# A change to a kernel

A Trainium2 kernel in raw Bass. Each change is traced through the code before it is run; then its result is given, and at the end why.

## The kernel

This version passes the check below. Parts that the changes do not touch are left out, as marked.

~~~python
from contextlib import ExitStack
import numpy as np
import concourse.bass as bass
from concourse import mybir
F32 = mybir.dt.float32
F32R = mybir.dt.float32r
F16 = mybir.dt.float16
BF16 = mybir.dt.bfloat16
I32 = mybir.dt.int32
ALU = mybir.AluOpType
ACT = mybir.ActivationFunctionType
AX = mybir.AxisListType
P = 128
HEAD = 32
HG = P // HEAD
CHUNK = 512
EPS = 1e-5
FILL = -1e9
def after(eng, semaphore, count):
    if not isinstance(count, int) or count > 0:
        eng.wait_ge(semaphore, count)
def build(nc, x, ctx, mask, g_xattn, g_ffn, w_q, w_kv, w_proj, b_proj, g_x, b_x, g_kv, b_kv,
          ln_gamma, ln_beta, fc1_q, fc1_scales, fc1_bias, fc2_q, fc2_scales, fc2_bias, out):
    B, S, D = x.shape
    KEYS = ctx.shape[1]
    F = fc1_q.shape[1]
    KB = D // P
    FB = F // P
    TT = CHUNK // P
    NCHUNK = B * S // CHUNK
    SCALE = HEAD ** -0.5
    assert B == 2 and KEYS == P and KB == HG and FB % 4 == 0 and NCHUNK % 2 == 0
# ... lines 33 to 42 left out
    with ExitStack() as whole:
        def sb(name, shape, dt, scope=whole):
            return scope.enter_context(nc.sbuf_tensor(name, shape, dt))
# ... lines 46 to 55 left out
        with ExitStack() as attn:
# ... lines 57 to 60 left out
            k_hi, k_lo = (ab(n, [P, B, KB, HG, KEYS], F32R) for n in ("k_hi", "k_lo"))
            v_parts = [ab(f"v{n}", [P, B, D], BF16) for n in range(3)]
            fill_col = ab("fill_col", [P, B], F32)
            minus_row = ab("minus_row", [P, HG, KEYS], F32R)
            ones16 = ab("ones16", [P, HEAD], BF16)
            bp_rows = ab("bp_rows", [P, D], F32)
            max_row = [ab(f"max_row{n}", [P, CHUNK], F32R) for n in range(2)]
# ... lines 68 to 70 left out
def setup(nc, env):
    g = env.get
    (ctx, mask, w_q, w_kv, w_proj, b_proj, ident, cols, gates, half_gate, expo, b2_rows, k_hi, k_lo, v_parts,
     fill_col, minus_row, ones16, bp_rows, max_row) = (g(n) for n in (
         "ctx", "mask", "w_q", "w_kv", "w_proj", "b_proj", "ident", "cols", "gates", "half_gate", "expo",
         "b2_rows", "k_hi", "k_lo", "v_parts", "fill_col", "minus_row", "ones16", "bp_rows", "max_row"))
    B, D, KB, FB, KEYS, TT = (g(n) for n in ("B", "D", "KB", "FB", "KEYS", "TT"))
# ... lines 78 to 80 left out
    with ExitStack() as scope:
        def sb(name, shape, dt):
            return scope.enter_context(nc.sbuf_tensor(name, shape, dt))
# ... lines 84 to 105 left out
        minus_f = sb("minus_f", [P, HG, KEYS], F32)
# ... lines 107 to 133 left out
        def _(act):
# ... lines 135 to 147 left out
            for k in range(KB):
                act.wait_ge(ctx_turned, k + 1)
                nc.scalar.activation(ctx_t[:, k, :], ps[k % 2][:, 0:B * KEYS], ACT.Identity,
                                     bias=bkv_c[:, k:k + 1], scale=gkv_c[:, k:k + 1]).then_inc(ctx_t_ready, 1)
# ... lines 152 to 154 left out
        def _(pool):
# ... lines 156 to 173 left out
            link(nc.gpsimd.affine_select(out=minus_f[:, :, :], in_=minus_f[:, :, :], compare_op=ALU.not_equal,
                                         fill=-1.0, base=0, pattern=[[-1, HG], [0, KEYS]], channel_multiplier=1))
            nc.gpsimd.tensor_copy(minus_row[:, :, :], minus_f[:, :, :])
            pool.wait_ge(act_step, 1)
            for k in range(KB):
                nc.gpsimd.tensor_tensor(g("wq_lo")[:, k, :], wq_raw[:, k, :], g("wq_hi")[:, k, :].bitcast(F32), ALU.subtract)
# ... lines 180 to 205 left out
        def _(dve):
# ... lines 207 to 210 left out
                dve.wait_ge(dve_step, done[0])
            nc.vector.memset(k_hi[:, :, :, :, :].bitcast(F32), 0.0)
            link(nc.vector.memset(k_lo[:, :, :, :, :].bitcast(F32), 0.0))
            dve.wait_ge(ctx_loaded, 16)
            for b in range(B):
                last = nc.vector.bn_stats(stats[:, b, :], ctx_sb[:, b, :])
            link(last)
            for b in range(B):
                last = nc.vector.bn_aggr(mean_var[:, b, :], stats[:, b, :])
            last.then_inc(ctx_stats, 1)
            dve.wait_ge(ctx_rstd, 1)
            for b in range(B):
                last = nc.vector.tensor_scalar(ctx_n[:, b, :], ctx_sb[:, b, :], mean_var[:, b, 0:1], rstd[:, b:b + 1],
                                               ALU.subtract, ALU.mult)
            last.then_inc(ctx_normed, 1)
            dve.wait_ge(vec_t, 1)
            nc.vector.tensor_copy(cols[:, :], ps_cols[:, 0:NV]).then_inc(cols_ready, 1)
            dve.wait_ge(mask_loaded, 16 * (1 + B))
            nc.vector.tensor_scalar(masked[:, :], mask_rows[:, :], 0.0, None, ALU.is_equal)
            link(nc.vector.tensor_scalar(valid[:, :], mask_rows[:, :], 0.0, None, ALU.not_equal))
            link(nc.vector.reduce_sum(n_valid[:, :], valid[:, :].rearrange("p (b k) -> p b k", b=B), AX.X))
            nc.vector.tensor_scalar(some_valid[:, :], n_valid[:, :], 1.0, None, ALU.min)
            link(nc.vector.tensor_scalar(divisor[:, :], n_valid[:, :], 1.0, None, ALU.max))
            link(nc.vector.reciprocal(inv_divisor[:, :], divisor[:, :]))
            link(nc.vector.tensor_scalar(fill_a[:, :], mask_col[:, :], 0.0, FILL, ALU.is_equal, ALU.mult))
            nc.vector.tensor_tensor(fill_col[:, :], fill_a[:, :], some_valid[:, :], ALU.mult)
            dve.wait_ge(tanh_ready, 2)
            dve.wait_ge(wp_loaded, 16)
            link(nc.vector.tensor_scalar(wp_raw[:, :, :], wp_raw[:, :, :], gates[:, 0:1], None, ALU.mult))
            link(nc.vector.tensor_copy(g("wp_hi")[:, :, :], wp_raw[:, :, :]))
            nc.vector.tensor_tensor(g("wp_lo")[:, :, :], wp_raw[:, :, :], g("wp_hi")[:, :, :].bitcast(F32), ALU.subtract)
            dve.wait_ge(bias_loaded, 32)
            nc.vector.tensor_scalar(bp_rows[:, :], bp_rows[:, :], gates[:, 0:1], None, ALU.mult)
            nc.vector.tensor_scalar(b2_rows[:, :], b2_rows[:, :], half_gate[:, :], None, ALU.mult)
            for m in range(KB):
                dve.wait_ge(k_done, m + 1)
                last = nc.vector.tensor_tensor(k_masked[:, m, :], ps_k[m][:, 0:B * KEYS], valid[:, :], ALU.mult)
            link(last)
            link(nc.vector.reduce_sum(k_sum[:, :, :], k_masked[:, :, :].rearrange("p m (b k) -> p m b k", b=B), AX.X))
            for b in range(B):
                last = nc.vector.tensor_scalar(k_mean[:, :, b], k_sum[:, :, b], inv_divisor[:, b:b + 1], None, ALU.mult)
            link(last)
            for m in range(KB):
                for b in range(B):
                    keys = slice(b * KEYS, (b + 1) * KEYS)
                    last = nc.vector.scalar_tensor_tensor(
                        out=k_full[:, m, b, :], in0=masked[:, keys], scalar=k_mean[:, m, b:b + 1],
                        in1=k_masked[:, m, keys], op0=ALU.mult, op1=ALU.add)
            link(last)
            for b in range(B):
                for j in range(HG):
                    at = slice(HEAD * j, HEAD * (j + 1))
                    last = nc.vector.tensor_copy(k_hi[at, b, :, j, :], k_full[at, :, b, :])
            link(last)
            for b in range(B):
                for j in range(HG):
                    at = slice(HEAD * j, HEAD * (j + 1))
                    nc.vector.tensor_tensor(k_lo[at, b, :, j, :], k_full[at, :, b, :], k_hi[at, b, :, j, :].bitcast(F32),
                                            ALU.subtract)
            for b in range(B):
                dve.wait_ge(v_done, b + 1)
                link(nc.vector.tensor_copy(v_parts[0][:, b, :], ps_v[b][:, :]))
                link(nc.vector.tensor_tensor(v_rest[:, b, :], ps_v[b][:, :], v_parts[0][:, b, :], ALU.subtract))
                link(nc.vector.tensor_copy(v_parts[1][:, b, :], v_rest[:, b, :]))
                nc.vector.tensor_tensor(v_parts[2][:, b, :], v_rest[:, b, :], v_parts[1][:, b, :], ALU.subtract)
def split_product(nc, out, stationary, moving):
    n = len(stationary)
    for k, ((s_hi, s_lo), (m_hi, m_lo)) in enumerate(zip(stationary, moving)):
        nc.tensor.matmul(out, s_hi, m_hi, start=(k == 0), stop=False)
        nc.tensor.matmul(out, s_hi, m_lo, start=False, stop=False)
        last = nc.tensor.matmul(out, s_lo, m_hi, start=False, stop=(k == n - 1))
    return last
def attention(nc, env):
    g = env.get
    eps, pause = g("eps"), g("pause")
    (wq_hi, wq_lo, wp_hi, wp_lo, k_hi, k_lo, v_parts, fill_col, minus_row, ones16, bp_rows, max_row, ident, expo,
     gx_c, bx_c, x_chunks, x_tiles, x1_tiles) = (g(n) for n in (
         "wq_hi", "wq_lo", "wp_hi", "wp_lo", "k_hi", "k_lo", "v_parts", "fill_col", "minus_row", "ones16", "bp_rows",
         "max_row", "ident", "expo", "gx_c", "bx_c", "x_chunks", "x_tiles", "x1_tiles"))
    B, D, KB, TT, KEYS, NCHUNK, SCALE = (g(n) for n in ("B", "D", "KB", "TT", "KEYS", "NCHUNK", "SCALE"))
# ... lines 291 to 297 stand in the diff
        def sem(name):
            return scope.enter_context(nc.semaphore(name))
        x_in = sb("x_in", [P, TT, D], F32)
        x_norm = sb("x_norm", [P, TT, D], F32)
        xt_f = [sb(f"xt_f{n}", [P, CHUNK], F32) for n in range(2)]
        xt_hi = [sb(f"xt_hi{n}", [P, KB, CHUNK], F32R) for n in range(2)]
        xt_lo = [sb(f"xt_lo{n}", [P, KB, CHUNK], F32R) for n in range(2)]
        q_f = [sb(f"q_f{n}", [P, CHUNK], F32) for n in range(2)]
# ... lines 306 to 312 stand in the diff
        o_f = [sb(f"o_f{n}", [P, CHUNK], F32) for n in range(2)]
        o_hi = [sb(f"o_hi{n}", [P, KB, CHUNK], F32R) for n in range(2)]
        o_lo = [sb(f"o_lo{n}", [P, KB, CHUNK], F32R) for n in range(2)]
        x_res = [sb(f"x_res{n}", [P, D], F32) for n in range(2)]
        x1_out = [sb(f"x1_out{n}", [P, D], F32) for n in range(2)]
        stats = sb("x_stats", [P, TT, 6], F32)
        mean_var = sb("x_mean_var", [P, TT, 2], F32)
        ln_a, ln_r1, ln_b, ln_c, ln_r2, ln_r = (sb(n, [P, TT], F32) for n in
                                                ("ln_a", "ln_r1", "ln_b", "ln_c", "ln_r2", "ln_r"))
        def psum(name):
            return scope.enter_context(nc.psum_tensor(name, [P, 512], F32))
        ps_max = [psum("ps_max0"), psum("ps_max1")]
        ps_s = [psum("ps_s0"), psum("ps_s1")]
        ps_o, ps_den = psum("ps_o"), psum("ps_den")
        ps_qm = psum("ps_qm")
        ps_xp = psum("ps_xp")
        x_loaded = sem("x_loaded")
        res_loaded = [sem("res_loaded0"), sem("res_loaded1")]
        x1_stored = [sem("x1_stored0"), sem("x1_stored1")]
        (stats_some, stats_ready, ln_step, rstd_ready, norm_ready, xt_turned, xt_f_ready, xt_hi_ready, xt_lo_ready,
         q_done, q_f_ready, q_hi_ready, q_lo_ready, max_done, max_taken, max_turned, max_row_ready, s_done,
         p_f_ready, p_hi_ready, p_lo_dve, p_lo_pool, pv_done, den_inv, o_f_ready, o_hi_ready, o_lo_ready,
         proj_done, x1_ready, res_biased) = (sem(n) for n in (
             "stats_some", "stats_ready", "ln_step", "rstd_ready", "norm_ready", "xt_turned", "xt_f_ready",
             "xt_hi_ready", "xt_lo_ready", "q_done", "q_f_ready", "q_hi_ready", "q_lo_ready", "max_done",
             "max_taken", "max_turned", "max_row_ready", "s_done", "p_f_ready", "p_hi_ready", "p_lo_dve",
             "p_lo_pool", "pv_done", "den_inv", "o_f_ready", "o_hi_ready", "o_lo_ready", "proj_done", "x1_ready",
             "res_biased"))
        def real(i, k, n):
            return not isinstance(i, int) or 0 <= PER * i + k < n
        def every_step(eng, step):
            for k in range(FIRST, PER):
                step(0, k)
            with eng.Fori(1, LOOPS - 1) as i:
                for k in range(PER):
                    step(i, k)
            for k in range(LAST - PER * (LOOPS - 1)):
                step(LOOPS - 1, k)
        block = scope.enter_context(nc.Block())
        @block.sync
        def _(sp):
            def load_x(i, c):
                if real(i, KB * c, UNITS):
                    n = 2 * i + c
                    source = x_chunks[c % 2, i + c // 2, :, :, :]
                    sp.lower_val(source.offset * 4)
                    after(sp, norm_ready, TT * n)
                    sp.dma_start(x_in[:, :, :], source).then_inc(x_loaded, 16)
            def step(i, k):
                if k % KB == 0:
                    load_x(i, k // KB + 2)
                tile = k - 4
                if real(i, tile, UNITS):
                    c, t = tile // KB, tile % KB
                    source = x_tiles[c % 2, i + c // 2, t, :, :]
                    sp.lower_val(source.offset * 4)
                    after(sp, x1_ready, PER * i + tile - 1)
                    sp.dma_start(x_res[t % 2][:, :], source).then_inc(res_loaded[t % 2], 16)
                tile = k - 5
                if real(i, tile, UNITS):
                    c, t = tile // KB, tile % KB
                    target = x1_tiles[c % 2, i + c // 2, t, :, :]
# ... lines 375 to 381 stand in the diff
        @block.tensor
        def _(pe):
            def queries(i, k):
                v, c, m = PER * i + k, (k // KB) % 2, k % KB
                after(pe, xt_hi_ready, KB * (v // KB + 1) if isinstance(i, int) else KB * (2 * i + k // KB + 1))
                after(pe, xt_lo_ready, KB * (v // KB + 1) if isinstance(i, int) else KB * (2 * i + k // KB + 1))
                after(pe, q_f_ready, v)
                after(pe, max_row_ready, v - 1)
# ... lines 390 to 399 stand in the diff
                                     start=True, stop=True).then_inc(max_done, 1)
            def turn_maxima(i, k):
                v = PER * i + k
                after(pe, max_taken, TT * (v + 1))
                after(pe, q_f_ready, v + 2 if real(i, k + 1, UNITS) else v + 1)
                after(pe, max_row_ready, v)
                for t in range(TT):
                    last = nc.tensor.transpose(ps_qm[0:HG, t * P:(t + 1) * P], maxima[k % 2][:, t, :], ident[:, :])
                last.then_inc(max_turned, 1)
            def scores(i, k, j):
                v, b, m = PER * i + k, (k // KB) % 2, k % KB
                if j == 0:
                    after(pe, q_lo_ready, v + 1)
                    after(pe, max_row_ready, v + 1)
                after(pe, p_hi_ready, HG * v + j - 1)
                to = ps_s[j % 2][:, :]
                nc.tensor.matmul(to, k_hi[:, b, m, j, :], q_hi[k % 4][:, :], start=True, stop=False)
                nc.tensor.matmul(to, k_hi[:, b, m, j, :], q_lo[k % 4][:, :], start=False, stop=False)
                nc.tensor.matmul(to, k_lo[:, b, m, j, :], q_hi[k % 4][:, :], start=False, stop=False)
                nc.tensor.matmul(to, minus_row[:, j, :], max_row[k % 2][:, :], start=False, stop=True).then_inc(s_done, 1)
            def weighted_values(i, k):
                v, b, m = PER * i + k, (k // KB) % 2, k % KB
                after(pe, p_hi_ready, HG * (v + 1))
                after(pe, p_lo_dve, (HG - 1) * (v + 1))
                after(pe, p_lo_pool, v + 1)
                after(pe, o_f_ready, v)
                terms = [(v_parts[0], p_hi), (v_parts[1], p_hi), (v_parts[2], p_hi), (v_parts[0], p_lo), (v_parts[1], p_lo)]
                for n, (part, probs) in enumerate(terms):
                    for j in range(HG):
                        h = HG * m + j
                        nc.tensor.matmul(ps_o[HEAD * j:HEAD * (j + 1), :], part[:, b, h * HEAD:(h + 1) * HEAD], probs[j][:, :],
                                         start=(n == 0), stop=(n == len(terms) - 1))
                for n, probs in enumerate((p_hi, p_lo)):
                    for j in range(HG):
# ... lines 434 to 446 stand in the diff
            def project(i, k):
                tile, c, t = PER * i + k, (k // KB) % 2, k % KB
                chunk = 2 * i + k // KB
# ... lines 450 to 457 stand in the diff
            def step(i, k):
# ... lines 459 to 481 stand in the diff
            def take_queries(i, k):
                v = PER * i + k
                after(act, q_done, v + 1)
                after(act, q_hi_ready, v - 1)
                after(act, q_lo_ready, v - 1)
                nc.scalar.activation(q_f[k % 2][:, :], ps_qm[:, :], ACT.Identity, scale=SCALE).then_inc(q_f_ready, 1)
# ... lines 488 to 504 stand in the diff
                nc.scalar.activation(xt_f[n % 2][:, :], ps_xp[:, :], ACT.Identity, bias=bx_c[:, n:n + 1],
                                     scale=gx_c[:, n:n + 1]).then_inc(xt_f_ready, 1)
            def take_maxima(i, k):
                v = PER * i + k
                after(act, max_turned, v + 1)
                after(act, s_done, HG * (v - 1))
                nc.scalar.copy(max_row[k % 2][0:HG, :], ps_qm[0:HG, :]).then_inc(max_row_ready, 1)
            def outputs_hi(i, k):
                v, c, m = PER * i + k, (k // KB) % 2, k % KB
                after(act, o_f_ready, v + 1)
                after(act, proj_done, KB * (2 * i + k // KB - 1))
                nc.scalar.copy(o_hi[c][:, m, :], o_f[k % 2][:, :]).then_inc(o_hi_ready, 1)
# ... lines 517 to 536 stand in the diff
            def queries_hi(i, k):
                v = PER * i + k
                after(dve, q_f_ready, v + 1)
                after(dve, s_done, HG * (v - 3))
                nc.vector.tensor_copy(q_hi[k % 4][:, :], q_f[k % 2][:, :]).then_inc(q_hi_ready, 1)
            def take_max(i, k):
                v = PER * i + k
                after(dve, max_turned, v - 1)
                for t in range(TT):
# ... lines 546 to 555 stand in the diff
                nc.vector.tensor_tensor(o_f[k % 2][:, :], ps_o[:, :], inv_den[:, :], ALU.mult).then_inc(o_f_ready, 1)
            def probabilities_lo(i, k, j):
# ... lines 558 to 569 stand in the diff
                tile = PER * i + k
                after(dve, proj_done, tile + 1)
                after(dve, res_biased, tile + 1)
                if real(i, k - 2, UNITS):
                    after(dve, x1_stored[k % 2], 8 * (tile - k % 2))
                nc.vector.tensor_tensor(x1_out[k % 2][:, :], ps_xp[:, :], x_res[k % 2][:, :], ALU.add).then_inc(x1_ready, 1)
            def row_stats(i, c):
                if not real(i, KB * c, UNITS):
                    return
                chunk = 2 * i + c
                after(dve, x_loaded, 16 * (chunk + 1))
                for t in range(TT):
                    nc.vector.bn_stats(stats[:, t, :], x_in[:, t, :]).then_inc(stats_some, 1)
                after(dve, rstd_ready, chunk)
                after(dve, stats_some, TT * (chunk + 1))
                nc.vector.memset(pause[:, :], 0.0)
                for t in range(TT):
                    last = nc.vector.bn_aggr(mean_var[:, t, :], stats[:, t, :])
                last.then_inc(stats_ready, 1)
            def normalise_rows(i, c):
                if not real(i, KB * c, UNITS):
                    return
                chunk = 2 * i + c
                after(dve, rstd_ready, chunk + 1)
                after(dve, stats_ready, chunk + 1)
                after(dve, xt_turned, KB * chunk)
                for t in range(TT):
# ... lines 597 to 622 stand in the diff
        def _(pool):
            def queries_lo(i, k):
                v = PER * i + k
                after(pool, q_hi_ready, v + 1)
                after(pool, s_done, HG * (v - 3))
                nc.gpsimd.tensor_tensor(q_lo[k % 4][:, :], q_f[k % 2][:, :], q_hi[k % 4][:, :].bitcast(F32),
                                        ALU.subtract).then_inc(q_lo_ready, 1)
            def bias_residual(i, k):
                tile = PER * i + k
                after(pool, res_loaded[k % 2], 8 * (tile - k % 2) + 16)
                nc.gpsimd.tensor_tensor(x_res[k % 2][:, :], x_res[k % 2][:, :], bp_rows[:, :], ALU.add).then_inc(res_biased, 1)
            def outputs_lo(i, k):
                v, c, m = PER * i + k, (k // KB) % 2, k % KB
                after(pool, o_hi_ready, v + 1)
# ... lines 637 to 647 stand in the diff
            def probabilities_lo(i, k, j):
# ... lines 649 to 655 stand in the diff
                chunk = 2 * i + c
                after(pool, stats_ready, chunk + 1)
                after(pool, norm_ready, TT * chunk)
                var = mean_var[:, :, 1]
                nc.gpsimd.tensor_tensor(ln_a[:, :], var, eps[:, :], ALU.add).then_inc(ln_step, 1)
                after(pool, ln_step, 6 * chunk + 1)
                nc.gpsimd.tensor_tensor(ln_r1[:, :], ln_a[:, :], expo[:, 0, :], ALU.pow).then_inc(ln_step, 1)
                after(pool, ln_step, 6 * chunk + 2)
                nc.gpsimd.tensor_tensor(ln_b[:, :], var, ln_r1[:, :], ALU.mult).then_inc(ln_step, 1)
                after(pool, ln_step, 6 * chunk + 3)
                nc.gpsimd.tensor_tensor(ln_c[:, :], ln_b[:, :], ln_r1[:, :], ALU.mult).then_inc(ln_step, 1)
                after(pool, ln_step, 6 * chunk + 4)
                nc.gpsimd.tensor_tensor(ln_a[:, :], ln_c[:, :], eps[:, :], ALU.add).then_inc(ln_step, 1)
                after(pool, ln_step, 6 * chunk + 5)
                nc.gpsimd.tensor_tensor(ln_r2[:, :], ln_a[:, :], expo[:, 0, :], ALU.pow).then_inc(ln_step, 1)
                after(pool, ln_step, 6 * chunk + 6)
                nc.gpsimd.tensor_tensor(ln_r[:, :], ln_r1[:, :], ln_r2[:, :], ALU.mult).then_inc(rstd_ready, 1)
# ... lines 673 to 689 stand in the diff
    g = env.get
    eps, pause = g("eps"), g("pause")
    (gates, half_gate, expo, b2_rows, ident, lng_c, lnb_c, b1_c, x1_chunks, out_tiles, fc1_q, fc1_scales, fc2_q,
     fc2_scales) = (g(n) for n in (
         "gates", "half_gate", "expo", "b2_rows", "ident", "lng_c", "lnb_c", "b1_c", "x1_chunks", "out_tiles",
         "fc1_q", "fc1_scales", "fc2_q", "fc2_scales"))
    B, D, F, KB, FB, TT, NCHUNK = (g(n) for n in ("B", "D", "F", "KB", "FB", "TT", "NCHUNK"))
    LAG = 2
    PER = 2 * FB
    STEPS = NCHUNK * FB
    LOOPS = STEPS // PER
    with ExitStack() as scope:
        def sb(name, shape, dt):
            return scope.enter_context(nc.sbuf_tensor(name, shape, dt))
        def sem(name):
            return scope.enter_context(nc.semaphore(name))
        w1_hi, w1_lo = sb("w1_hi", [P, KB, F], F32R), sb("w1_lo", [P, KB, F], F32R)
        w2_hi, w2_lo = sb("w2_hi", [P, FB, D], F32R), sb("w2_lo", [P, FB, D], F32R)
        dequantise(nc, env, w1_hi, w1_lo, w2_hi, w2_lo)
        x1 = [sb(f"x1_{n}", [P, TT, D], F32) for n in range(2)]
        x1_norm = sb("x1_norm", [P, TT, D], F32)
        ht_f = [sb(f"ht_f{n}", [P, CHUNK], F32) for n in range(2)]
        ht_hi = [sb(f"ht_hi{n}", [P, KB, CHUNK], F32R) for n in range(2)]
        ht_lo = [sb(f"ht_lo{n}", [P, KB, CHUNK], F32R) for n in range(2)]
        y_f = [sb(f"y_f{n}", [P, CHUNK], F32) for n in range(2)]
        y_hi = [sb(f"y_hi{n}", [P, CHUNK], F32R) for n in range(4)]
        y_lo = [sb(f"y_lo{n}", [P, CHUNK], F32R) for n in range(4)]
        out_sb = [sb(f"out_sb{n}", [P, D], F32) for n in range(2)]
        stats = sb("y_stats", [P, TT, 6], F32)
        mean_var = sb("y_mean_var", [P, TT, 2], F32)
        ln_a, ln_r1, ln_b, ln_c, ln_r2, ln_s2, ln_r, u_scale = (
            sb(n, [P, TT], F32) for n in ("fa", "fr1", "fb", "fc", "fr2", "fs2", "fr", "u_scale"))
        def psum(name):
            return scope.enter_context(nc.psum_tensor(name, [P, 512], F32))
        ps_y = [psum("ps_y0"), psum("ps_y1")]
        ps_h = [psum("ps_h0"), psum("ps_h1")]
        ps_z = [psum(f"ps_z{t}") for t in range(TT)]
        x1_loaded = [sem("x1_loaded0"), sem("x1_loaded1")]
        out_stored = [sem("out_stored0"), sem("out_stored1")]
        (stats_some, stats_ready, ln_step, scales_ready, norm_ready, sum_ready, base_ready, h_turned, h_f_ready,
         h_hi_ready, h_lo_ready, y_done, y_f_ready, y_hi_ready, y_lo_ready, z_used, z_done, out_ready) = (
            sem(n) for n in ("f_stats_some", "f_stats_ready", "f_ln_step", "f_scales_ready", "f_norm_ready",
                             "sum_ready", "base_ready", "h_turned", "h_f_ready", "h_hi_ready", "h_lo_ready", "y_done",
                             "y_f_ready", "y_hi_ready", "y_lo_ready", "z_used", "z_done", "out_ready"))
        def every_step(eng, step):
            for k in range(-FB, PER):
                step(0, k)
            with eng.Fori(1, LOOPS - 1) as i:
                for k in range(PER):
                    step(i, k)
            for k in range(PER + LAG + 1):
                step(LOOPS - 1, k)
        def real(i, k):
            return not isinstance(i, int) or 0 <= PER * i + k < STEPS
        LOAD, STATS, SCALES, NORM, TURN, BASE = 3, 5, 6, 7, 10, 14
        EVACUATE = LAG
        block = scope.enter_context(nc.Block())
        @block.sync
        def _(sp):
            def step(i, k):
                c, f = k // FB, k % FB
                if f == LOAD and real(i, FB * (c + 1)):
                    chunk = 2 * i + c + 1
                    source = x1_chunks[(c + 1) % 2, i + (c + 1) // 2, :, :, :]
                    sp.lower_val(source.offset * 4)
                    after(sp, out_ready, TT * (chunk - 1))
                    sp.dma_start(x1[(c + 1) % 2][:, :, :], source)\
                        .then_inc(x1_loaded[(c + 1) % 2], 16)
                if f == EVACUATE and real(i, FB * (c - 1)):
                    for t in range(TT):
                        target = out_tiles[(c - 1) % 2, i + (c - 1) // 2, t, :, :]
                        sp.lower_val(target.offset * 4)
                        after(sp, out_ready, TT * (2 * i + c - 1) + t + 1)
                        sp.dma_start(target, out_sb[t % 2][:, :])\
                            .then_inc(out_stored[t % 2], 16)
            every_step(sp, step)
            for s in out_stored:
                sp.wait_ge(s, 16 * TT // 2 * NCHUNK)
        @block.tensor
        def _(pe):
            def hidden(i, k):
                s, c, f = PER * i + k, (k // FB) % 2, k % FB
# ... lines 772 to 778 left out
            def sums(i, k):
                s, f = PER * i + k, k % FB
# ... lines 781 to 791 left out
            def turn_h(i, c, n):
# ... lines 793 to 795 left out
                after(pe, norm_ready, TT * (chunk + 1))
# ... lines 797 to 809 left out
        def _(act):
            def step(i, k):
                if real(i, k):
                    s, f = PER * i + k, k % FB
# ... lines 814 to 816 left out
                    nc.scalar.activation(y_f[f % 2][:, :], ps_y[f % 2][:, :], ACT.Silu, bias=b1_c[:, f:f + 1]).then_inc(y_f_ready, 1)
                if TURN <= k % FB < TURN + KB and real(i, FB * (k // FB + 1)):
                    n = k % FB - TURN
                    job = KB * (2 * i + k // FB + 1) + n
                    after(act, h_turned, job + 1)
                    after(act, h_hi_ready, job - 1)
                    after(act, h_lo_ready, job - 1)
                    nc.scalar.activation(ht_f[n % 2][:, :], ps_h[n % 2][:, :], ACT.Identity, bias=lnb_c[:, n:n + 1],
# ... lines 825 to 827 left out
        def _(dve):
            def split_hidden(i, k):
                s, f = PER * i + k, k % FB
# ... lines 831 to 834 left out
                nc.vector.tensor_tensor(y_lo[f % 4][:, :], y_f[f % 2][:, :], y_hi[f % 4][:, :].bitcast(F32),
                                        ALU.subtract).then_inc(y_lo_ready, 1)
            def split_h(i, c, n):
# ... lines 838 to 842 left out
                nc.vector.tensor_tensor(ht_lo[c % 2][:, n, :], ht_f[n % 2][:, :], ht_hi[c % 2][:, n, :].bitcast(F32),
                                        ALU.subtract).then_inc(h_lo_ready, 1)
# ... lines 845 to 852 left out
            def step(i, k):
# ... lines 854 to 872 left out
                if f == NORM:
# ... lines 874 to 876 left out
                    for t in range(TT):
                        nc.vector.tensor_scalar(x1_norm[:, t, :], x1[b][:, t, :], mean_var[:, t, 0:1], ln_r[:, t:t + 1],
                                                ALU.subtract, ALU.mult).then_inc(norm_ready, 1)
                if TURN <= f < TURN + KB:
                    split_h(i, c + 1, f - TURN)
                if f == BASE:
                    for t in range(TT):
                        after(dve, norm_ready, TT * chunk + t + 1)
# ... lines 885 to 888 left out
        def _(pool):
            def step(i, k):
# ... lines 891 to 894 left out
                if f == SCALES:
                    after(pool, stats_ready, chunk + 1)
                    after(pool, norm_ready, TT * chunk)
# ... lines 898 to 920 left out
def dequantise(nc, env, w1_hi, w1_lo, w2_hi, w2_lo):
# ... lines 922 to 924 left out
    D, F, KB, FB = (g(n) for n in ("D", "F", "KB", "FB"))
    NB = FB // 4
    with ExitStack() as scope:
# ... lines 928 to 952 left out
        def _(dve):
            for n in range(pieces):
# ... lines 955 to 961 left out
                if n < KB:
                    nc.vector.tensor_tensor(lo[n], w_f[n % 2][:, :], hi[n].bitcast(F32), ALU.subtract).then_inc(lo_ready, 1)
                else:
                    nc.vector.scalar_tensor_tensor(out=lo[n], in0=w_f[n % 2][:, :], scalar=half_gate[:, :], in1=hi[n].bitcast(F32),
                                                   op0=ALU.mult, op1=ALU.subtract).then_inc(lo_ready, 1)
# ... lines 967 to 991 left out
~~~

## The check

Each version is built for the chip and then run in the instruction-level simulator with its race detector on. The run must end, and the outputs must be finite and agree with the reference within bounds. A version can fail by a data race, a semaphore race, a deadlock, NaN or inf, wrong values, a read of memory that it has not written, or a refusal by the build. The simulator fills memory that was never written with NaN and refuses most reads of bytes that still belong to an earlier tile.

## Change 1, to the kernel above

~~~diff
--- before.py
+++ after.py
@@ -291,7 +291,8 @@
     UNITS = NCHUNK * KB
     PER = 2 * KB
     LOOPS = UNITS // PER
-    FIRST, LAST = -6, UNITS + 5
+    AHEAD = KB + 2
+    FIRST, LAST = -2 * KB, UNITS + 5
     with ExitStack() as scope:
         def sb(name, shape, dt):
             return scope.enter_context(nc.sbuf_tensor(name, shape, dt))
@@ -306,7 +307,7 @@
         q_hi = [sb(f"q_hi{n}", [P, CHUNK], F32R) for n in range(4)]
         q_lo = [sb(f"q_lo{n}", [P, CHUNK], F32R) for n in range(4)]
         maxima = [sb(f"maxima{n}", [P, TT, HG], F32) for n in range(2)]
-        p_f = [sb(f"p_f{n}", [P, CHUNK], F32) for n in range(2)]
+        p_f = [sb(f"p_f{n}", [P, CHUNK], F32) for n in range(HG)]
         p_hi = [sb(f"p_hi{n}", [P, CHUNK], F16) for n in range(HG)]
         p_lo = [sb(f"p_lo{n}", [P, CHUNK], F16) for n in range(HG)]
         inv_den = sb("inv_den", [P, CHUNK], F32)
@@ -375,7 +376,6 @@
                     sp.lower_val(target.offset * 4)
                     after(sp, x1_ready, PER * i + tile + 1)
                     sp.dma_start(target, x1_out[t % 2][:, :]).then_inc(x1_stored[t % 2], 16)
-            load_x(0, 0)
             every_step(sp, step)
             for s in x1_stored:
                 sp.wait_ge(s, 16 * UNITS // 2)
@@ -390,10 +390,10 @@
                 block = slice(m * P, (m + 1) * P)
                 split_product(nc, ps_qm[:, :], [(wq_hi[:, n, block], wq_lo[:, n, block]) for n in range(KB)],
                               [(xt_hi[c][:, n, :], xt_lo[c][:, n, :]) for n in range(KB)]).then_inc(q_done, 1)
-            def scores_for_max(i, k):
+            def scores_for_max(i, k, tiles):
                 v, b, m = PER * i + k, (k // KB) % 2, k % KB
                 after(pe, q_hi_ready, v + 1)
-                for t in range(TT):
+                for t in tiles:
                     after(pe, max_taken, TT * v + t - 1)
                     nc.tensor.matmul(ps_max[t % 2][:, :], q_hi[k % 4][:, t * P:(t + 1) * P],
                                      k_hi[:, b, m, :, :].rearrange("p j n -> p (j n)"),
@@ -434,13 +434,11 @@
                         last = nc.tensor.matmul(ps_den[HEAD * j:HEAD * (j + 1), :], ones16[:, :], probs[j][:, :],
                                                 start=(n == 0), stop=(n == 1))
                 last.then_inc(pv_done, 1)
-            def turn_x(i, c, n):
-                if not real(i, KB * c, UNITS):
-                    return
-                chunk = 2 * i + c
-                after(pe, norm_ready, TT * (chunk + 1))
-                after(pe, xt_f_ready, KB * chunk + n)
-                after(pe, x1_ready, KB * (chunk - 1) + n // 2 - 5 + n % 2)
+            def turn_x(i, k):
+                job, n = PER * i + k, k % KB
+                after(pe, norm_ready, TT * (2 * i + k // KB + 1))
+                after(pe, xt_f_ready, job)
+                after(pe, x1_ready, job - AHEAD - 5)
                 for t in range(TT):
                     last = nc.tensor.transpose(ps_xp[:, t * P:(t + 1) * P], x_norm[:, t, n * P:(n + 1) * P], ident[:, :])
                 last.then_inc(xt_turned, 1)
@@ -450,8 +448,8 @@
                 after(pe, o_hi_ready, KB * (chunk + 1))
                 after(pe, o_lo_ready, KB * (chunk + 1))
                 after(pe, x1_ready, tile)
-                turned = KB * (chunk + 2) + (3, 4, 4, 5)[t]
-                after(pe, xt_f_ready, min(turned, KB * NCHUNK) if isinstance(i, int) else turned)
+                turned = tile + 5 + AHEAD + 1
+                after(pe, xt_f_ready, min(turned, UNITS) if isinstance(i, int) else turned)
                 tokens = slice(t * P, (t + 1) * P)
                 split_product(nc, ps_xp[:, :], [(o_hi[c][:, n, tokens], o_lo[c][:, n, tokens]) for n in range(KB)],
                               [(wp_hi[:, n, :], wp_lo[:, n, :]) for n in range(KB)]).then_inc(proj_done, 1)
@@ -459,23 +457,20 @@
                 if real(i, k + 2, UNITS):
                     queries(i, k + 2)
                 if real(i, k + 1, UNITS):
-                    scores_for_max(i, k + 1)
+                    scores_for_max(i, k + 1, (0, 1))
+                if real(i, k + AHEAD, UNITS):
+                    turn_x(i, k + AHEAD)
+                if real(i, k + 1, UNITS):
+                    scores_for_max(i, k + 1, (2, 3))
                 if real(i, k - 1, UNITS):
                     weighted_values(i, k - 1)
                 if real(i, k, UNITS):
-                    scores(i, k, 0)
-                    scores(i, k, 1)
-                if k % KB in (0, 1):
-                    turn_x(i, k // KB + 1, 2 * (k % KB))
+                    for j in range(HG):
+                        scores(i, k, j)
+                if real(i, k + 1, UNITS):
+                    turn_maxima(i, k + 1)
                 if real(i, k - 5, UNITS):
                     project(i, k - 5)
-                if real(i, k, UNITS):
-                    scores(i, k, 2)
-                    scores(i, k, 3)
-                if k % KB in (0, 1):
-                    turn_x(i, k // KB + 1, 2 * (k % KB) + 1)
-                if real(i, k + 1, UNITS):
-                    turn_maxima(i, k + 1)
             every_step(pe, step)
         @block.scalar
         def _(act):
@@ -488,17 +483,15 @@
             def probabilities(i, k, j):
                 v, b = PER * i + k, (k // KB) % 2
                 after(act, s_done, HG * v + j + 1)
-                if j == 1:
+                if j == HG - 1:
                     after(act, p_lo_pool, v)
                 else:
-                    after(act, p_lo_dve, (HG - 1) * v + {0: 0, 2: 1, 3: 2}[j])
-                nc.scalar.activation(p_f[j % 2][:, :], ps_s[j % 2][:, :], ACT.Exp, bias=fill_col[:, b:b + 1]).then_inc(p_f_ready, 1)
+                    after(act, p_lo_dve, (HG - 1) * (v - 1) + j + 1)
+                nc.scalar.activation(p_f[j][:, :], ps_s[j % 2][:, :], ACT.Exp, bias=fill_col[:, b:b + 1]).then_inc(p_f_ready, 1)
                 after(act, pv_done, v)
                 nc.scalar.activation(p_hi[j][:, :], ps_s[j % 2][:, :], ACT.Exp, bias=fill_col[:, b:b + 1]).then_inc(p_hi_ready, 1)
-            def take_x(i, c, n):
-                if not real(i, KB * c, UNITS):
-                    return
-                job = KB * (2 * i + c) + n
+            def take_x(i, k):
+                job, n = PER * i + k, k % KB
                 after(act, xt_turned, job + 1)
                 after(act, xt_hi_ready, job - 1)
                 after(act, xt_lo_ready, job - 1)
@@ -517,20 +510,15 @@
             def step(i, k):
                 if real(i, k + 2, UNITS):
                     take_queries(i, k + 2)
+                if real(i, k + AHEAD, UNITS):
+                    take_x(i, k + AHEAD)
                 if real(i, k, UNITS):
-                    probabilities(i, k, 0)
-                    probabilities(i, k, 1)
+                    for j in range(HG):
+                        probabilities(i, k, j)
+                if real(i, k + 1, UNITS):
+                    take_maxima(i, k + 1)
                 if real(i, k - 1, UNITS):
                     outputs_hi(i, k - 1)
-                if k % KB in (0, 1):
-                    take_x(i, k // KB + 1, 2 * (k % KB))
-                if real(i, k, UNITS):
-                    probabilities(i, k, 2)
-                    probabilities(i, k, 3)
-                if k % KB in (0, 1):
-                    take_x(i, k // KB + 1, 2 * (k % KB) + 1)
-                if real(i, k + 1, UNITS):
-                    take_maxima(i, k + 1)
             every_step(act, step)
         @block.vector
         def _(dve):
@@ -546,10 +534,13 @@
                     after(dve, max_done, TT * v + t + 1)
                     nc.vector.reduce_max(maxima[k % 2][:, t, :], ps_max[t % 2][:, :].rearrange("p (j n) -> p j n", j=HG),
                                          AX.X).then_inc(max_taken, 1)
+            def invert_sums(i, k):
+                v = PER * i + k
+                after(dve, pv_done, v + 1)
+                after(dve, o_f_ready, v)
+                nc.vector.reciprocal(inv_den[:, :], ps_den[:, :]).then_inc(den_inv, 1)
             def normalise(i, k):
                 v = PER * i + k
-                after(dve, pv_done, v + 1)
-                nc.vector.reciprocal(inv_den[:, :], ps_den[:, :]).then_inc(den_inv, 1)
                 after(dve, o_hi_ready, v - 1)
                 after(dve, o_lo_ready, v - 1)
                 after(dve, den_inv, v + 1)
@@ -558,12 +549,10 @@
                 v = PER * i + k
                 after(dve, p_f_ready, HG * v + j + 1)
                 after(dve, p_hi_ready, HG * v + j + 1)
-                nc.vector.tensor_tensor(p_lo[j][:, :], p_f[j % 2][:, :], p_hi[j][:, :], ALU.subtract).then_inc(p_lo_dve, 1)
-            def x_hi(i, c, n):
-                if not real(i, KB * c, UNITS):
-                    return
-                chunk = 2 * i + c
-                after(dve, xt_f_ready, KB * chunk + n + 1)
+                nc.vector.tensor_tensor(p_lo[j][:, :], p_f[j][:, :], p_hi[j][:, :], ALU.subtract).then_inc(p_lo_dve, 1)
+            def x_hi(i, k):
+                c, n, chunk = k // KB, k % KB, 2 * i + k // KB
+                after(dve, xt_f_ready, PER * i + k + 1)
                 after(dve, q_done, KB * (chunk - 1))
                 nc.vector.tensor_copy(xt_hi[c % 2][:, n, :], xt_f[n % 2][:, :]).then_inc(xt_hi_ready, 1)
             def add_residual(i, k):
@@ -597,26 +586,24 @@
                     nc.vector.tensor_scalar(x_norm[:, t, :], x_in[:, t, :], mean_var[:, t, 0:1], ln_r[:, t:t + 1],
                                             ALU.subtract, ALU.mult).then_inc(norm_ready, 1)
             def step(i, k):
+                if real(i, k + 1, UNITS):
+                    take_max(i, k + 1)
                 if real(i, k + 2, UNITS):
                     queries_hi(i, k + 2)
-                if real(i, k + 1, UNITS):
-                    take_max(i, k + 1)
+                if real(i, k + AHEAD, UNITS):
+                    x_hi(i, k + AHEAD)
+                if real(i, k - 1, UNITS):
+                    invert_sums(i, k - 1)
+                if real(i, k, UNITS):
+                    for j in range(HG - 1):
+                        probabilities_lo(i, k, j)
                 if real(i, k - 1, UNITS):
                     normalise(i, k - 1)
-                if real(i, k, UNITS):
-                    probabilities_lo(i, k, 0)
-                    probabilities_lo(i, k, 1)
-                if k % KB in (0, 1):
-                    x_hi(i, k // KB + 1, 2 * (k % KB))
                 if real(i, k - 5, UNITS):
                     add_residual(i, k - 5)
-                if real(i, k, UNITS):
-                    probabilities_lo(i, k, 2)
-                if k % KB in (0, 1):
-                    x_hi(i, k // KB + 1, 2 * (k % KB) + 1)
-                if k % KB == 2:
+                if k % KB == 0:
                     row_stats(i, k // KB + 2)
-                if k % KB == 3:
+                if k % KB == 1:
                     normalise_rows(i, k // KB + 2)
             every_step(dve, step)
         @block.gpsimd
@@ -637,11 +624,9 @@
                 after(pool, proj_done, KB * (2 * i + k // KB - 1))
                 nc.gpsimd.tensor_tensor(o_lo[c][:, m, :], o_f[k % 2][:, :], o_hi[c][:, m, :].bitcast(F32),
                                         ALU.subtract).then_inc(o_lo_ready, 1)
-            def x_lo(i, c, n):
-                if not real(i, KB * c, UNITS):
-                    return
-                chunk = 2 * i + c
-                after(pool, xt_hi_ready, KB * chunk + n + 1)
+            def x_lo(i, k):
+                c, n, chunk = k // KB, k % KB, 2 * i + k // KB
+                after(pool, xt_hi_ready, PER * i + k + 1)
                 after(pool, q_done, KB * (chunk - 1))
                 nc.gpsimd.tensor_tensor(xt_lo[c % 2][:, n, :], xt_f[n % 2][:, :], xt_hi[c % 2][:, n, :].bitcast(F32),
                                         ALU.subtract).then_inc(xt_lo_ready, 1)
@@ -649,7 +634,7 @@
                 v = PER * i + k
                 after(pool, p_f_ready, HG * v + j + 1)
                 after(pool, p_hi_ready, HG * v + j + 1)
-                nc.gpsimd.tensor_tensor(p_lo[j][:, :], p_f[j % 2][:, :], p_hi[j][:, :], ALU.subtract).then_inc(p_lo_pool, 1)
+                nc.gpsimd.tensor_tensor(p_lo[j][:, :], p_f[j][:, :], p_hi[j][:, :], ALU.subtract).then_inc(p_lo_pool, 1)
             def row_scales(i, c):
                 if not real(i, KB * c, UNITS):
                     return
@@ -673,17 +658,15 @@
             def step(i, k):
                 if real(i, k + 2, UNITS):
                     queries_lo(i, k + 2)
-                if real(i, k - 1, UNITS):
-                    outputs_lo(i, k - 1)
-                if k % KB in (0, 1):
-                    x_lo(i, k // KB + 1, 2 * (k % KB))
+                if real(i, k + AHEAD, UNITS):
+                    x_lo(i, k + AHEAD)
                 if real(i, k - 5, UNITS):
                     bias_residual(i, k - 5)
                 if real(i, k, UNITS):
-                    probabilities_lo(i, k, 3)
-                if k % KB in (0, 1):
-                    x_lo(i, k // KB + 1, 2 * (k % KB) + 1)
-                if k % KB == 2:
+                    probabilities_lo(i, k, HG - 1)
+                if real(i, k - 1, UNITS):
+                    outputs_lo(i, k - 1)
+                if k % KB == 0:
                     row_scales(i, k // KB + 2)
             every_step(pool, step)
 def feed_forward(nc, env):
~~~

### Trace

1. Hunks in order.
- Constants: AHEAD = KB+2 = 6, FIRST = -2*KB = -8 (was -6), LAST unchanged.
- `p_f`: two buffers become HG = 4.
- sync: `load_x(0, 0)` before the loop is dropped.
- PE: `scores_for_max` takes a tile list; `turn_x` is per step with job = PER*i+k, and its waits change; `project` waits for `tile + 5 + AHEAD + 1`; the step order is new.
- ACT: `probabilities` waits and the `p_f[j]` index; `take_x` per step; new order.
- DVE: `invert_sums` is split from `normalise`; `x_hi` per step; new order; row_stats moves to k%KB==0, normalise_rows to 1.
- Pool: `x_lo` per step, new order, row_scales at k%KB==0.

2. Prologue. KB = HG = 4, PER = 8, so `range(-8, 8)` runs with i = 0. At k=-8, `load_x(0, -2+2)` loads chunk 0; at k=-4 chunk 1, at 0 chunk 2, at 4 chunk 3. The dropped call is therefore replaced. DVE at k=-8: row_stats chunk 0; k=-7: normalise chunk 0. PE at k=-6: k+6=0, turn_x job 0, needing norm_ready 4. At k=-4, DVE does row_stats 1, and normalises at -3. PE job 4 at k=-2 needs norm_ready 8. All are earlier in program order.

3. Epilogue: `range(LAST - 8*(LOOPS-1))` gives k = 0..12. At i = LOOPS-1, k=12: project k-5 = 7, the last tile. `real` for int i bounds k+6 to k<=1. For k=0, row_stats c=2 gives KB*c=8, not real. Inside Fori, `real` is True always: i up to LOOPS-2, k+6 = 13 is below the final unit. With k-5 = -5, i>=1 gives tile >= 3. Sound.

4. Indices with negative or large k. turn_x's chunk is `2*i + k//KB`, with argument k up to 13: k//KB=3, chunk 2i+3, wait TT*(2i+4). Who makes norm_ready that high? In trip i, normalise_rows c = k//KB+2 is 2 at k=1 and 3 at k=5. Job k+6=8..11 (k=2..5) needs chunk 2i+2, made at k=1; jobs 12, 13 (k=6,7) need chunk 2i+3, made at k=5. In the next trip k=0,1 gives arguments 6,7: chunk 2i+1, already made. Fine. `x_hi` uses c%2 with c=k//KB, parity equal to the chunk's. `xt_f[n % 2]` follows job parity. Good.

5. x_norm reuse: `normalise_rows` waits xt_turned KB*chunk. Chunk 2i+2 normalises in step k=1; it needs 8i+8 turns. PE turns job 8i+7 in step k=1 (8i+1+6). This is DVE's last action of step 1, so does PE's turn_x in step 1 need later DVE work? It waits xt_f_ready job=8i+7 (ACT step 0's take_x), x1_ready job-11 = 8i-4, norm_ready old. Before it come queries(k+2) and scores_for_max(k+1, (0,1)), whose waits on DVE are met by its work up to step 0. No cycle through DVE's step end. Pool's row_scales at step 0 needs stats_ready from DVE's step 0 and norm_ready TT*chunk, old. DVE normalise at 1 needs rstd_ready chunk+1. Fine.

6. row_stats: x_loaded 16*(chunk+1). load_x waits norm_ready TT*n, the previous chunk normalised: n=2i+2 needs chunk 2i+1, done in step k=-3. bn_stats overwriting `stats` has no wait of its own in row_stats but x_loaded, which covers the previous bn_aggr reading `stats`. The loader waited norm_ready of the previous chunk, whose normalise waits stats_ready chunk+1, so x_loaded implies that bn_aggr finished. `mean_var` is rewritten after rstd_ready chunk and also after prior normalises, covered by x_loaded via norm_ready. Sound.

7. ps_xp shared by turn_x and project. PE step s: turn_x(s+6), later project(s-5). turn_x(job) waits x1_ready job-11 = s-5. Projects before it in PE order are tiles up to s-6, so x1_ready s-5 means tile s-6 added. xt_f_ready job means the previous transposes were read. project(s-5) waits turned = (s-5)+12 = s+7 xt_f_ready, i.e. job s+6 taken, and x1_ready tile. At the end it is clamped to UNITS for int i. In the prologue project starts at k=5: turned=12; UNITS is at least 16 given LOOPS>=2. Good.

8. ps_qm shared by queries and turn_maxima. PE order: queries(s+2) in step s, turn_maxima(s+1) late in step s. queries(v=s+2) waits q_f_ready v and max_row_ready v-1 = s+1, i.e. maxima of unit s taken, from step s-1's turn_maxima(s). Good. turn_maxima(v=s+1) waits q_f_ready v+2 = s+3, i.e. query s+2 taken. Good. scores(s) waits max_row_ready s+1, the maxima of unit s turned in the step before. Good.

9. ACT cycle test. ACT step s: take_queries(s+2), take_x(s+6), probabilities(s,0..3), take_maxima(s+1), outputs_hi(s-1). PE queries(s+2) needs max_row_ready s+1, from ACT step s-1. PE's weighted_values(s-1) needs o_f_ready s-1 (DVE step s-1 normalise(s-2)), p_lo_dve 3s (DVE step s-1), p_lo_pool s. ACT probabilities(s,0) needs p_lo_dve 3(s-1)+1, old; p_hi needs pv_done s, from weighted_values(s-1), which PE reaches before scores(s). take_maxima(s+1) needs max_turned s+2, which PE does after scores(s), whose p_hi_ready waits ACT has met. It also waits s_done HG*s, old. outputs_hi(s-1) needs o_f_ready s, made by DVE step s normalise(s-1), and proj_done KB*(chunk-1).

10. proj_done in outputs_hi: unit s-1 of chunk q needs 4(q-1) tiles projected, freeing chunk q-2's buffer. At s-1=4q, s=4q+1, projected tiles before step s are up to s-6 = 4q-5, count 4q-4 = 4(q-1). Met by step s-1. Pool outputs_lo(s-1) is the same. project(s-5) at tile t of chunk q, s=4q+5+t, needs o_hi_ready 4(q+1): unit 4q+3 is produced in step 4q+4, before 4q+5. Good.

11. DVE order: take_max(s+1), queries_hi(s+2), x_hi(s+6), invert_sums(s-1), lo(s,0..2), normalise(s-1), add_residual(s-5), stats. take_max(s+1) needs max_done up to 4(s+2): PE does tiles 0,1, then turn_x, then 2,3. Tiles need q_hi_ready s+2, from DVE step s-1 (unit s+1). turn_x needs xt_f_ready s+6, from ACT step s-1, and x1_ready s-5, from DVE step s-1 (tile s-6). ACT step s-1's take_x precedes its probabilities. PE first runs queries(s+2), needing xt_hi_ready KB*(chunk of s+2 +1).

12. That count: v=s+2 with v%4=0 needs jobs to v+3 = s+5, produced by x_hi in step s-1. Met. x_hi itself waits q_done KB*(chunk-1): job s+6=4q needs q_done 4q-4 = s+2, i.e. query s+1, PE step s-1. Good. With v=0, k=-2: jobs to 3, x_hi at k=-3. Good.

13. add_residual(s-5) waits proj_done s-4, PE's last action in step s. PE reaches it needing scores(s,3), hence p_hi_ready 4s+2 for j=3; ACT probabilities(s,1). ACT's probabilities(s,3) waits p_lo_pool s, old. turn_maxima needs max_taken 4(s+2) (DVE first action) and q_f_ready s+3. project needs xt_f_ready s+7, taken in ACT step s, and o_hi/o_lo. No DVE action after add_residual feeds these. normalise(s-1) needs o_hi_ready s-2, old, and o_lo_ready. Pool's bias_residual(s-5) comes before and waits res_loaded. The sync load waits x1_ready tile-1 at tile=s-4, that is s-5 tiles added, tile s-6, so x_res is free (t%2). Sync issues this before the store of s-5; in step s the store waits x1_ready s-4. The residual for s-5 was loaded in step s-1. Fine.

14. res-load in sync step k=s precedes store; load_x at s=4m waits norm_ready TT*n with n = m+2: chunk m+1, normalised in DVE step 4m-3. Needs nothing newer from sync. row_stats at step 4m waits x_loaded for this load. Sync reaches step 4m after step 4m-1's store, x1_ready 4m-5 from DVE step 4m-1. Good.

15. DVE/Pool data hazards in p buffers. p_f[j] for v, j<3 waits p_lo_dve 3(v-1)+j+1: increments come in order, so reader (v-1,j) is done. j=3: p_lo_pool v. At v=0 the count is -2+j ≤ 0 for an int, skipped. Inside Fori v≥8, positive. p_hi[j] rewrite: pv_done v covers PE; the DVE/Pool readers by the earlier wait. p_lo[j] rewrite by DVE for v needs pv_done v: its p_hi_ready wait follows ACT's pv_done wait. scores(j) reuses ps_s[j%2] after p_hi_ready 4v+j-1; both exps are complete through the in-order count. For j=0 that means (v-1, 2), the same bank. Good.

16. New split: does `invert_sums` rewrite inv_den while the old multiply still reads it? `after(dve, o_f_ready, v)` closes the previous multiply. Then `normalise` waits den_inv v+1. ps_den and ps_o rewriting by weighted_values(v) waits o_f_ready v, whose multiply waited den_inv. Between DVE and PE, pv_done v+1 holds until the last group. Good.

17. Other reuses under the new order. q_f[k%2] is rewritten after q_hi_ready v-1 and q_lo_ready v-1. q_hi[k%4] for s+2 waits s_done HG*(v-3), meaning unit v-4 scored; the scores_for_max readers of v-4 precede on PE. max_row[k%2] waits s_done HG*(v-1), unit v-2 scored. maxima: take_max waits max_turned v-1. ps_max[t%2] waits max_taken 4v+t-1, also for tiles 2,3: 4v+1 and 4v+2, reachable. xt_f[n%2] waits hi and lo at job-1. `o_f[k%2]` waits o_hi, o_lo v-1.

18. Pool cycle: queries_lo(s+2) needs q_hi_ready (DVE step s, after take_max); x_lo(s+6) needs xt_hi_ready; bias_residual; probabilities_lo(s,3) needs ACT p_hi(s,3); outputs_lo(s-1) needs ACT outputs_hi(s-1), which needs DVE normalise(s-1). row_scales at s=4m needs stats from DVE step s. DVE's row_stats comes after add_residual(s-5), which needs project(s-5), needing o_lo_ready from unit s-2 at the latest, pool step s-1. No ring. take_max(s+1) first on DVE: take_queries(s+2) on ACT needs q_hi_ready s+1, q_lo_ready s+1, i.e. earlier steps. PE's tiles do not need it.

19. Cold start: step k=-1 scores_for_max(0), turn_maxima(0) with q_f_ready 2: query 1 issued in step -1. Good. Space: two more [128,512] f32 buffers add 4 KiB per partition; the full total cannot be formed, since allocations on omitted lines are not shown. The visible attention buffers: x_in 8, x_norm 8, xt_f 4, xt_hi/lo 32, q_f 4, q_hi/lo 16, p_f 8, p_hi/lo 8, inv_den 2, o_f 4, o_hi/lo 32, x_res 4, x1_out 4: about 134 KiB. Outer: k_hi/k_lo 2·4·4·128·4 = 16 KiB each, 32; v_parts 6; minus_row 2; bp_rows 2; max_row 4: 46. With D=512, wq and wp hi/lo take 8 each, 32 if stored as [P,KB,D]. Sum about 212 KiB.

20. The Trainium skill's SBUF page gives about 208 KiB usable after the 16 KiB scratch. In bytes: is the 212 right? x_in is 4·512·4 = 8192; with x_norm 16384; xt_f 4096; xt_hi, xt_lo four of 8192 = 32768; q_f 4096; q_hi, q_lo eight of 2048 = 16384; p_f 8192; p_hi, p_lo eight of 1024 = 8192; inv_den 2048; o_f 4096; o_hi, o_lo 32768; x_res, x1_out 8192. Total 137216. Outer: 32768 + 6144 (three of 2·512·2) + 2048 + 2048 + 4096 + 64 + 8 = 47176. Weights 32768. Sum 217160, against 208 KiB = 212992. Before the change it was 213064 by the same sum, also above 212992, yet that version builds.

21. That disagreement must be resolved: the passing code proves either that the scratch is not wholly reserved in this builder or that a weight shape on the left-out lines is smaller. With the 224 KiB active size, 229376, 217160 leaves 12216 bytes for `ident`, `cols`, `b2_rows` (2048) and small tensors, about 3 KiB. The scratch carve-out cannot be 16 KiB in full here, and nothing printed puts the limit between 213064 and 217160 bytes.

22. Forecast. Every reused buffer and bank keeps a wait that matches the new order, and no ring of waits appears. The riskiest access is the transpose into `ps_xp` between projections, closed by `after(pe, x1_ready, job - AHEAD - 5)` and by `turned = tile + 5 + AHEAD + 1`. The remaining doubt is the 4 KiB of space. The version is expected to pass.

Verdict before the run: it passes the check (chance of passing: 82 in 100).

### Result

The version passed the check.

## Why change 1 passed

A near version failed with a data race:

~~~text
RaceCondition: Single-core race (core 0)
WRITE(x_in) without proper synchronization with prior op WRITE(x_in) that updates x_loaded to 16, but this WRITE only waited on x_loaded >= 0. Both are SDMA packets (numbered per (queue, engine) ring, over the whole run, in the order their producers registered them): prior is packets on HWDGE queue of SP (qSPDynamicHW) engines 0,1,2,3,4,5,6,7,8,9,10,11,12,13,14,15 (#10 on engine 0); current is packets on HWDGE queue of SP (qSPDynamicHW) engines 0,1,2,3,4,5,6,7,8,9,10,11,12,13,14,15 (#11 on engine 0): same ring (engine 0), but no packet from #10 up to (not including) #11 carries DMB or WB, and  [cut]
[cut]
~~~

From that version to this one:

~~~diff
--- before.py
+++ after.py
@@ -377,5 +377,4 @@
                     after(sp, x1_ready, PER * i + tile + 1)
                     sp.dma_start(target, x1_out[t % 2][:, :]).then_inc(x1_stored[t % 2], 16)
-            load_x(0, 0)
             every_step(sp, step)
             for s in x1_stored:
~~~

The fragile place is the first load of `x_in`. With the old `FIRST` of -6, no step below -4 satisfies `k % KB == 0`: step -4 loads chunk 1, so chunk 0 needed the separate `load_x(0, 0)`. `FIRST, LAST = -2 * KB, UNITS + 5` starts the steps at -8. There `load_x(i, k // KB + 2)` is `load_x(0, 0)`, so the step itself loads chunk 0, and dropping the standalone call leaves one load per chunk.

The near version kept both. Each has n = 0, and `after(sp, norm_ready, TT * n)` emits no wait for an integer 0. The message names exactly this: a second WRITE(x_in) that "only waited on x_loaded >= 0" after a first that "updates x_loaded to 16". The deciding rule is in the message and in the Trainium skill's DMA page: two DMAs on one queue that write the same bytes are not ordered by the queue; a wait that covers the first one's completion semaphore, directly or through another engine, orders them.

Not run: the extra 16 would also let chunk 1's wait for 32 pass on two loads of chunk 0.

Later loads are safe because `norm_ready` at `TT * n` means the previous chunk has been read by `normalise_rows`. The moved work on `ps_xp` and `ps_qm` keeps its paired waits, as `turned = tile + 5 + AHEAD + 1` shows.

On a chip. No chip run of this version is shown, and a pass in the simulator leaves that open.

The trace in hindsight. The forecast was right. Step 2 decided it: step -8 issues chunk 0's load, "The dropped call is therefore replaced". It stopped there and did not say that keeping both calls would race on `x_in`. The recounted waits of steps 3 to 18 hold.

Step 21 overreaches with "The scratch carve-out cannot be 16 KiB in full here". That rests on declarations in left-out lines, and the step itself had just allowed a smaller weight shape. The sums 217160 and 213064 recount correctly under the assumed weight shapes, with `ident`, `cols` and the small tensors outside them. The pass settles that the added 4096 bytes fit, but not where the limit lies. Step 19's weight shapes are likewise inferred from use.

To carry over. When a software-pipelined loop's first step is moved earlier, list which prologue steps now issue each load. Check that every standalone priming load is still needed exactly once, since a repeat with a zero-count wait is unordered and also inflates the load semaphore.
